# A change to a kernel

A Trainium2 kernel in raw Bass. Each change is traced through the code before it is run; then its result is given, and at the end why.

## The inputs

From the reference program:

~~~python
kernel_name = 'mk_conv_attn_hybrid_d2_conv_nchw128_1d9f73'
~~~

The reference program's inputs, by name, type and shape:

~~~text
x: float32 [4, 128, 64, 64]
L0_conv_pe: float32 [4096, 128]
L0_conv_norm_g: float32 [128]
L0_conv_norm_b: float32 [128]
L0_conv_conv1_w: float32 [128, 1, 3, 3]
L0_conv_conv1_b: float32 [128]
L0_conv_ca1_w: float32 [32, 128]
L0_conv_ca2_w: float32 [128, 32]
L0_conv_conv2_w: float32 [128, 1, 3, 3]
L0_conv_conv2_b: float32 [128]
L0_conv_head_w: float32 [1, 128]
L0_conv_head_b: float32 [1]
L0_conv_in_proj_w: float32 [512, 128]
L0_conv_conv1d_w: float32 [256, 4]
L0_conv_conv1d_b: float32 [256]
L0_conv_x_proj_w: float32 [40, 256]
L0_conv_dt_proj_w: float32 [256, 8]
L0_conv_dt_proj_b: float32 [256]
L0_conv_A_log: float32 [256, 16]
L0_conv_D: float32 [256]
L0_conv_out_proj_w: float32 [128, 256]
L1_attn_W_qkv: float32 [128, 384]
L1_attn_W_out: float32 [128, 128]
L1_attn_b_out: float32 [128]
L1_ffn_router_w: float32 [128, 8]
L1_ffn_router_b: float32 [8]
L1_ffn_expert_w: float32 [8, 128, 128]
L1_ffn_expert_b: float32 [8, 128]
~~~

## The kernel

This version passes the check below. Parts that the changes do not touch are left out, as marked.

~~~python
import numpy as np
import concourse.bass as bass
from concourse import mybir
from contextlib import ExitStack
F32, BF16, F16, I32 = mybir.dt.float32, mybir.dt.bfloat16, mybir.dt.float16, mybir.dt.int32
ALU, ACT, AX = mybir.AluOpType, mybir.ActivationFunctionType, mybir.AxisListType
B, C, H, W = 4, 128, 64, 64
L = H * W
PS = 4
NP_ = (H // PS) * (W // PS)
TT = NP_ // 128
OFF = PS * PS
NT = TT * OFF
DI, DS, DR, DC = 2 * C, 16, C // 16, 4
HD = DI // 128
CH = 512
NCH = L // CH
# ... lines 18 to 31 left out
class Kernel:
    def __init__(self, nc, ctx, ins, out, batches=B):
# ... lines 34 to 40 left out
        self.wz = sb("wz", [128, DI])
        self.wx = sb("wx", [128, DI])
        self.taps = sb("taps", [128, HD, DC])
        self.xpw = sb("xpw", [128, HD, 128])
# ... lines 45 to 89 left out
    def bank(self, n, cols=CH, at=0):
        return self.ps[:, n * CH + at:n * CH + at + cols]
# ... lines 92 to 102 left out
def setup(k):
# ... lines 104 to 115 left out
    pieces.append((k.wx[:, :], w["in_projT"][:, 0:DI]))
    pieces.append((k.wz[:, :], w["in_projT"][:, DI:2 * DI]))
# ... lines 118 to 127 left out
    for g in range(3):
        for h in range(HD):
            late.append((k.xpw[:, h, 32 * g:32 * g + 32], w["x_projT"][h * 128:(h + 1) * 128, DR:DR + 2 * DS]))
    for h in range(HD):
        late.append((k.xpw[:, h, 96:96 + DR], w["x_projT"][h * 128:(h + 1) * 128, 0:DR]))
# ... lines 133 to 137 left out
    with nc.Block() as block:
        @block.sync
        def _(sp):
            sp.sem_inc(k.sem("stored"), 32)
# ... lines 142 to 182 left out
        def _(dve):
            for t in (k.hwin[:, :], k.xpw[:, :, :], k.dtw[:, :], k.expb[:, :, :], k.small[:, :], k.routw[:, :]):
# ... lines 185 to 196 left out
def score_and_sort(k, b):
# ... lines 198 to 203 left out
    S = k.small
# ... lines 205 to 233 left out
    with nc.Block() as block:
# ... lines 235 to 244 left out
        def _(pool):
# ... lines 246 to 249 left out
            for t in range(TT):
                for y in range(PS):
                    pool.tensor_scalar(patch_tiles(xp, t, y), patch_order(x, t, y), gm, rstd, ALU.subtract, ALU.mult)\
                        .then_inc(k.sem("patches_ready"), 1)
        @block.vector
        def _(dve):
            step = Chain(dve, vch)
            for n in range(2):
                for t in range(PT):
                    dve.tensor_scalar(diag[:, n, t, :], k.ident[:, :], k.convw[:, n, t:t + 1], None, ALU.mult).then_inc(diag_s, 1)
# ... lines 260 to 263 left out
            dve.scalar_tensor_tensor(g2[:, 1:2], mv[:, 0:1], mv[:, 0:1], mv[:, 1:2], ALU.mult, ALU.add).then_inc(gn_in, 1)
            dve.wait_ge(gn_sum, 1)
            step(dve.tensor_copy(gm, k.bank(0, 1)))
            step(dve.tensor_tensor(t0, gm, gm, ALU.mult))
            step(dve.tensor_tensor(t0, k.bank(0, 1, 1), t0, ALU.subtract))
            dve.tensor_scalar(t0, t0, 1e-5, None, ALU.add).then_inc(gn_var, 1)
            dve.wait_ge(gn_std, 1)
            step(dve.reciprocal(rstd, rstd))
            step(dve.tensor_tensor(t1, rstd, rstd, ALU.mult))
            step(dve.tensor_tensor(t1, t1, t0, ALU.mult))
            step(dve.tensor_scalar(t1, t1, -0.5, 1.5, ALU.mult, ALU.add))
            step(dve.tensor_tensor(rstd, rstd, t1, ALU.mult))
            dve.wait_ge(border, 4)
            dve.tensor_scalar(inner[0], x.rearrange("p (h w) -> p h w", w=W), gm, rstd, ALU.subtract, ALU.mult).then_inc(xn, 1)
            def taps(i, g):
                dve.wait_ge(conv, NG * i + g + 1)
                for j in range(PT, 9):
                    if j > PT:
                        dve.wait_ge(taps_s, (NG * i + g) * (9 - PT) + (j - PT))
                    ins = dve.scalar_tensor_tensor(group(feat, g), tap(i, g, j), k.convw[:, i, j:j + 1],
                                                   group(k.ps, pair(i, g)) if j == PT else group(feat, g), ALU.mult, ALU.add)
# ... lines 285 to 290 left out
            step(dve.scalar_tensor_tensor(rows[1], rows[0], -1.0 / C, rows[0], ALU.mult, ALU.mult))
            dve.tensor_tensor(rows[1], k.bank(7), rows[1], ALU.add).then_inc(pv, 1)
# ... lines 293 to 295 left out
            dve.tensor_scalar(ctot, ctot, 1.0 / L, None, ALU.mult).then_inc(csm, 1)
# ... lines 297 to 302 left out
            for g in range(NT // 4):
                dve.wait_ge(tr, g + 1)
                dve.tensor_tensor(xt[:, g * CH:(g + 1) * CH], k.bank(token_bank[g]), pe_t[:, g * CH:(g + 1) * CH], ALU.add)\
# ... lines 306 to 313 left out
            dve.tensor_scalar(rs, tmv[:, :, 1], 1e-5, None, ALU.add).then_inc(xtr, 1)
            dve.wait_ge(sigs, 2)
            step(dve.tensor_scalar(rows[3], rows[3], 0.3, None, ALU.mult))
            step(dve.scalar_tensor_tensor(rows[4], rows[2], 0.7, rows[3], ALU.mult, ALU.add))
# ... lines 318 to 320 left out
            dve.scalar_tensor_tensor(bd, rows[0][:, 0:32].unsqueeze(1).broadcast_to([128, NCH, 32]), 1.0 / OFF,
                                     k.rowmask[:, :, :], ALU.mult, ALU.mult).then_inc(bd_s, 1)
            dve.wait_ge(std, 1)
            step(dve.reciprocal(rs, rs))
            for i in range(NT):
                dve.tensor_scalar(xt[:, i * 128:(i + 1) * 128], xt[:, i * 128:(i + 1) * 128], tmv[:, i, 0:1], rs[:, i:i + 1],
                                  ALU.subtract, ALU.mult).then_inc(nrm, 1)
            dve.wait_ge(bc, 1)
            step(dve.tensor_copy(smb, k.bank(3, NP_)))
            for t in range(TT):
                step(dve.scalar_tensor_tensor(junk[:, 0:128], smb[:, 128 * t:128 * t + 128], 1.0, k.ident[:, :],
                                              ALU.mult, ALU.mult, accum_out=colv[:, t:t + 1]))
                step(dve.scalar_tensor_tensor(junk, smb, colv[:, t:t + 1], k.lower[:, t, :], ALU.is_equal, ALU.mult))
                step(dve.scalar_tensor_tensor(junk, smb, colv[:, t:t + 1], junk, ALU.is_gt, ALU.add,
# ... lines 335 to 427 left out
            for o in range(0, OFF, 2):
                if o == OFF - 2:
                    pe.wait_ge(k.sem("permt_ready"), 1)
                for oo in (o, o + 1):
                    for t in range(TT):
                        last = pe.matmul(k.bank(o // 2, NP_, (oo % 2) * NP_), xt[:, (t * OFF + oo) * 128:(t * OFF + oo + 1) * 128],
                                         k.perm[:, t, :], start=t == 0, stop=t == TT - 1)
                last.then_inc(pmm, 1)
    k.clear()
XC_AT, SZ_AT, DBC_AT, XI_AT = 0, 8192, 16384, 20480
STEPS_AT = 33792
def halves(t):
    return t.rearrange("p (h n) -> p h n", h=HD)
class Steps:
    def __init__(self, k, dt_banks):
        self.k, self.dt_banks = k, dt_banks
        at = [STEPS_AT]
        def take(cols):
            at[0] += cols
            return k.at(at[0] - cols, cols)
        self.dt, self.u = [take(HD * CH) for _ in range(2)], [take(HD * CH) for _ in range(2)]
        self.ab, self.onep, self.rx = take(HD * CH), take(HD * CH), take(HD * CH)
        self.rest = self.onep[:, 0:CH]
        self.pieces = [take(CH // 2).bitcast(BF16) for _ in range(2)]
        self.end = at[0]
        self.dbc = k.at(DBC_AT, L)
        self.xc = k.at(XC_AT, HD * L).rearrange("p (h n) -> p h n", h=HD)
        (self.dt_mm, self.ab_s, self.e_s, self.w_s, self.q_s, self.ln_s, self.rx_s, self.l1_s, self.dt_s, self.hi_s, self.mid_s,
         self.r_s, self.pc_s) = (k.sem(n) for n in (
             "dt_mm", "dt_abs", "dt_exp", "dt_onep", "dt_rest", "dt_ln", "dt_relu", "log1p", "dt_ready", "high_ready",
             "middle_ready", "remainder", "pieces_ready"))
    def credit_first(self, eng):
        for s, n in ((self.dt_mm, HD), (self.ab_s, 2), (self.e_s, 1), (self.w_s, 1), (self.q_s, 1), (self.ln_s, 1), (self.rx_s, 2),
                     (self.l1_s, 1), (self.dt_s, 2), (self.hi_s, 1), (self.mid_s, 1), (self.r_s, 1), (self.pc_s, 1)):
            eng.sem_inc(s, n)
    def tensor_dt(self, pe, c, h):
        k = self.k
        pe.matmul(k.bank(self.dt_banks[h]), k.dtw[:, h * 128:(h + 1) * 128], self.dbc[:, cols_of(c)], start=True, stop=True)\
            .then_inc(self.dt_mm, 1)
    def scalar_abs(self, act, c, h):
        k = self.k
        act.wait_ge(self.dt_mm, c * HD + (h + 1))
        bank, bias = k.bank(self.dt_banks[h]), k.cols[:, C_DTB + h:C_DTB + h + 1]
        act.activation(halves(self.ab)[:, h, :], bank, ACT.Abs, bias=bias).then_inc(self.ab_s, 1)
        act.activation(halves(self.rx)[:, h, :], bank, ACT.Relu, bias=bias).then_inc(self.rx_s, 1)
    def scalar_exp(self, act, c):
        act.wait_ge(self.ab_s, c * 2 + 2)
        act.activation(self.ab, self.ab, ACT.Exp, scale=-1.0).then_inc(self.e_s, 1)
    def scalar_one_plus(self, act, c):
        act.wait_ge(self.e_s, c + 1)
        act.wait_ge(self.pc_s, c + 1)
        act.activation(self.onep, self.ab, ACT.Identity, bias=self.k.cols[:, C_ONE:C_ONE + 1]).then_inc(self.w_s, 1)
    def scalar_log(self, act, c):
        act.wait_ge(self.q_s, c + 1)
        act.activation(self.onep, self.onep, ACT.Ln).then_inc(self.ln_s, 1)
    def scalar_high(self, act, c, q):
        act.activation(self.pieces[q][0:96, :], self.dbc[0:96, cols_of(c)], ACT.Copy).then_inc(self.hi_s, 1)
    def scalar_middle(self, act, c, q):
        act.wait_ge(self.r_s, c + 1)
        act.activation(self.pieces[q][0:64, :], self.rest[0:64, :], ACT.Copy).then_inc(self.mid_s, 1)
    def vector_rounding(self, dve, c):
        dve.wait_ge(self.w_s, c + 1)
        dve.scalar_tensor_tensor(self.ab, self.onep, 1.0, self.ab, ALU.subtract, ALU.subtract).then_inc(self.q_s, 1)
    def pool_wait(self, pool, sem, value):
        pool.wait_ge(sem, value)
        pool.sem_inc(self.k.sem("pool_waits_met"), 1)
    def pool_remainder(self, pool, c, q):
        self.pool_wait(pool, self.hi_s, c + 1)
        pool.tensor_tensor(self.rest[0:64, :], self.dbc[0:64, cols_of(c)], self.pieces[q][0:64, :], ALU.subtract).then_inc(self.r_s, 1)
    def pool_low(self, pool, c, q):
        self.pool_wait(pool, self.mid_s, c + 1)
        pool.tensor_tensor(self.pieces[q][0:32, :], self.rest[0:32, :], self.pieces[q][0:32, :], ALU.subtract).then_inc(self.pc_s, 1)
    def pool_softplus(self, pool, c, q, part):
        if part == 0:
            self.pool_wait(pool, self.ln_s, c + 1)
            pool.tensor_tensor(self.onep, self.onep, self.ab, ALU.subtract).then_inc(self.l1_s, 1)
        if part == 1:
            self.pool_wait(pool, self.l1_s, c + 1)
            self.pool_wait(pool, self.rx_s, c * 2 + 2)
            pool.tensor_tensor(self.dt[q], self.onep, self.rx, ALU.add).then_inc(self.dt_s, 1)
# ... lines 508 to 515 stand in the diff
    sz = k.at(SZ_AT, HD * L).rearrange("p (h n) -> p h n", h=HD)
    dbc = k.at(DBC_AT, L)
    xi = k.at(XI_AT, HD * (DC - 1 + L)).rearrange("p (h n) -> p h n", h=HD)
    xi_mm, z_mm, xp_mm, xi_ev, z_ev, xp_ev, tap_s, xc_s = (k.sem(n) for n in (
        "xi_mm", "z_mm", "xproj_mm", "xi_ready", "z_ready", "dbc_ready", "taps_added", "xc_ready"))
    with nc.Block() as block:
        @block.tensor
# ... lines 523 to 557 stand in the diff
                    act.activation(xc[:, h, cols_of(c)], xc[:, h, cols_of(c)], ACT.Silu,
                                   bias=k.cols[:, C_CB + h:C_CB + h + 1]).then_inc(xc_s, 1)
# ... lines 560 to 601 stand in the diff
                        if t == 0:
                            dve.tensor_scalar(out, src, w, None, ALU.mult).then_inc(tap_s, 1)
                        else:
                            dve.wait_ge(tap_s, c * (HD * DC) + (HD * (t - 1) + h + 1))
# ... lines 606 to 626 stand in the diff
def scan(k):
    nc = k.nc
    B_BANK, C_BANK, DA_BANK, Y_BANK = 0, 1, 2, 6
    steps = Steps(k, (C_BANK, C_BANK))
    xc = steps.xc
    sz = k.at(SZ_AT, HD * L).rearrange("p (h n) -> p h n", h=HD)
    low = [k.at(a, HD * CH) for a in range(DBC_AT + L, STEPS_AT, HD * CH)]
    dbx, hb, g = low[0:2], low[2:6], low[6:10]
    cs = [low[10 + i // 2][:, (i % 2) * CH:(i % 2 + 1) * CH] for i in range(4)]
    assert steps.end <= ARENA
    dt, u, pieces, dt_s, rx_s, pc_s = steps.dt, steps.u, steps.pieces, steps.dt_s, steps.rx_s, steps.pc_s
    b_mm, c_mm, y_mm, da_s, dbx_s, sc_s, hl_s, hc_s, cs_s, fin_s = (k.sem(n) for n in (
        "b_mm", "c_mm", "y_mm", "da_ready", "dbx_ready", "scan_done", "hlast_saved", "hc_ready", "c_copied", "chunk_done"))
    def da(s, h):
        return k.bank(DA_BANK + HD * (s % 2) + h)
    def chunks(body, eng):
        for q in range(2):
            body(q, q, True)
        with eng.Fori(1, NCH // 2 - 1) as cc:
            for q in range(2):
                body(cc * 2 + q, q, True)
        body(NCH - 2, 0, True)
        body(NCH - 1, 1, False)
    def first(c):
        return isinstance(c, int) and c == 0
    with nc.Block() as block:
        @block.tensor
        def _(pe):
            def total(c, s):
                pe.wait_ge(hc_s, c * DS + (s + 5))
                if s == 0:
                    pe.wait_ge(fin_s, c + 1)
                    for h in range(HD):
                        pe.matmul(k.bank(Y_BANK + h), k.dmat[:, h, :], xc[:, h, cols_of(c)], start=True, stop=False)
                for h in range(HD):
                    last = pe.matmul(k.bank(Y_BANK + h), k.ident[:, :], halves(g[s % 4])[:, h, :], start=False, stop=s == DS - 1)
                last.then_inc(y_mm, 1)
            def body(c, q, more):
                pe.wait_ge(pc_s, c + 1)
                for s in range(DS):
                    n = c * DS + s
                    pe.wait_ge(dbx_s, n + 1)
                    pe.matmul(k.bank(B_BANK), k.sel[:, s, :], pieces[q], start=True, stop=True).then_inc(b_mm, 1)
                    pe.wait_ge(cs_s, n + 1)
                    if more and 1 <= s <= HD:
                        pe.wait_ge(rx_s, c * HD + (s + HD))
                    pe.matmul(k.bank(C_BANK), k.sel[:, DS + s, :], pieces[q], start=True, stop=True).then_inc(c_mm, 1)
                    if s >= 4:
                        total(c, s - 4)
                    elif not first(c):
                        total(c - 1, s - 4 + DS)
                    if more and s < HD:
                        pe.wait_ge(cs_s, n + 2)
                        steps.tensor_dt(pe, c + 1, s)
            chunks(body, pe)
            for s in range(DS - 4, DS):
                total(NCH - 1, s)
        @block.scalar
        def _(act):
            def body(c, q, more):
                act.wait_ge(dt_s, c * 2 + 1)
                for s in range(DS):
                    n = c * DS + s
                    for h in range(HD):
                        act.wait_ge(sc_s, c * (2 * DS) + (2 * s + h + 5))
                        act.activation(da(s, h), halves(dt[q])[:, h, :], ACT.Exp, scale=k.amat[:, h, s:s + 1]).then_inc(da_s, 1)
                    act.wait_ge(c_mm, n + 1)
                    act.wait_ge(hc_s, n + 1)
                    act.activation(cs[s % 4], k.bank(C_BANK), ACT.Copy).then_inc(cs_s, 1)
                    if more and s == 0:
                        steps.scalar_high(act, c + 1, 1 - q)
                    if more and s < HD:
                        steps.scalar_abs(act, c + 1, s)
                    if more and s == 2:
                        steps.scalar_exp(act, c + 1)
                    if more and s == 3:
                        steps.scalar_middle(act, c + 1, 1 - q)
                    if more and s == 7:
                        steps.scalar_one_plus(act, c + 1)
                    if more and s == 10:
                        steps.scalar_log(act, c + 1)
            chunks(body, act)
        @block.gpsimd
        def _(pool):
            def wait(sem, value):
                steps.pool_wait(pool, sem, value)
            def body(c, q, more):
                for s in range(DS):
                    wait(sc_s, c * (2 * DS) + (2 * s + 2 + 8))
                    pool.tensor_copy(k.hlast[:, s, :, :], halves(hb[s % 4])[:, :, CH - 1:CH]).then_inc(hl_s, 1)
                    wait(cs_s, c * DS + (s + 2))
                    wait(y_mm, c * DS + (s + 1))
                    pool.tensor_tensor(halves(g[s % 4]), halves(hb[s % 4]), cs[s % 4].unsqueeze(1).broadcast_to([128, HD, CH]),
                                       ALU.mult).then_inc(hc_s, 1)
                    if more and s == 0:
                        steps.pool_remainder(pool, c + 1, 1 - q)
                    if more and s == 5:
                        steps.pool_low(pool, c + 1, 1 - q)
                    if more and s in (10, 11, 12):
                        steps.pool_softplus(pool, c + 1, 1 - q, (10, 11, 12).index(s))
            pool.memset(k.hlast[:, :, :, :], 0.0).then_inc(k.sem("h_zero"), 1)
            pool.wait_ge(k.sem("h_zero"), 1)
            pool.sem_inc(hl_s, DS)
            pool.sem_inc(hc_s, 4)
            chunks(body, pool)
        @block.vector
        def _(dve):
            def inject(c, q, s):
                if s == 0:
                    dve.wait_ge(dt_s, c * 2 + 2)
                dve.wait_ge(b_mm, c * DS + (s + 1))
                dve.wait_ge(sc_s, c * (2 * DS) + (2 * s + 6))
                dve.tensor_tensor(halves(dbx[s % 2]), halves(u[q]), k.bank(B_BANK).unsqueeze(1).broadcast_to([128, HD, CH]),
                                  ALU.mult).then_inc(dbx_s, 1)
            def finish(c):
                dve.wait_ge(y_mm, c * DS + (DS + 4))
                dve.tensor_tensor(sz[:, :, cols_of(c)], k.bank(Y_BANK, 2 * CH).rearrange("p (h n) -> p h n", h=HD), sz[:, :, cols_of(c)],
                                  ALU.mult).then_inc(fin_s, 1)
            def body(c, q, more):
                inject(c, q, 0)
                for s in range(DS):
                    n = c * DS + s
                    dve.wait_ge(hl_s, n + (DS - 3))
                    dve.wait_ge(hc_s, n + 1)
                    dve.wait_ge(dbx_s, n + 2)
                    for h in range(HD):
                        dve.wait_ge(da_s, c * (2 * DS) + (2 * s + h + 1))
                        dve.tensor_tensor_scan(halves(hb[s % 4])[:, h, :], da(s, h), halves(dbx[s % 2])[:, h, :],
                                               k.hlast[:, s, h, :], ALU.mult, ALU.add).then_inc(sc_s, 1)
                        if h == 0 and s < DS - 1:
                            inject(c, q, s + 1)
                    if more and s == 8:
                        steps.vector_rounding(dve, c + 1)
                    if s == 2 and not first(c):
                        finish(c - 1)
            dve.sem_inc(dbx_s, 1)
            dve.sem_inc(cs_s, 1)
            dve.sem_inc(sc_s, 8)
            dve.sem_inc(fin_s, 1)
            dve.sem_inc(y_mm, 4)
            steps.credit_first(dve)
            chunks(body, dve)
# ... lines 769 to 771 left out
def unsort(k, b):
# ... lines 773 to 777 left out
    with nc.Block() as block:
# ... lines 779 to 810 left out
        def _(act):
            for g in range(0, NT // 4):
                act.wait_ge(o_mm, g + 1)
                act.activation(om[:, g * CH:(g + 1) * CH], k.bank(g), ACT.Copy).then_inc(o_ev, 1)
# ... lines 815 to 827 left out
def normalize(k, dve, act, tn_at, x_at, eps):
    x, tn = k.at(x_at, L), k.at(tn_at, L)
    S = k.small
# ... lines 831 to 841 left out
    dve.tensor_scalar(rs, mv[:, :, 1], eps, None, ALU.add).then_inc(var_s, 1)
# ... lines 843 to 845 left out
    for i in range(NT):
        dve.tensor_scalar(tn[:, i * 128:(i + 1) * 128], x[:, i * 128:(i + 1) * 128], mv[:, i, 0:1], rs[:, i:i + 1],
                          ALU.subtract, ALU.mult).then_inc(tn_s, 1)
# ... lines 849 to 851 left out
S_MV, S_SSQ, S_MAX, S_SC, S_U, S_PART, S_WARM = 0, 100, 102, 104, 106, 112, 149
# ... lines 853 to 859 left out
def qkv(k):
# ... lines 861 to 870 left out
    S = k.small
    ssq, mx, sc, u = (S[:, a:a + n] for a, n in ((S_SSQ, 2), (S_MAX, 2), (S_SC, 2), (S_U, 1)))
    part = S[:, S_PART:S_PART + 4 * NCH].rearrange("p (w m c) -> p w m c", w=2, m=2)
# ... lines 874 to 877 left out
    with nc.Block() as block:
# ... lines 879 to 908 left out
        def _(act):
# ... lines 910 to 913 left out
            for g in range(NG):
                act.wait_ge(tr, g + 1)
                act.activation(tnt[:, g * CH:(g + 1) * CH], k.bank(g), ACT.Copy).then_inc(tr_ev, 1)
            for m in (K_, Q_):
                for c in range(NCH):
                    act.wait_ge(mm, m * NCH + c + 1)
                    act.activation(full[m][:, c * CH:(c + 1) * CH], k.bank(c), ACT.Copy).then_inc(kept, 1)
                    act.activation(square[m][:, c * CH:(c + 1) * CH], k.bank(c), ACT.Square,
                                   accum_out=part[:, 0, m, c:c + 1]).then_inc(sq_s, 1)
# ... lines 923 to 925 left out
            for g in range(NG):
                act.wait_ge(vmm, g + 1)
                act.activation(v[:, g * CH:(g + 1) * CH], k.bank(g), ACT.Copy).then_inc(vev, 1)
            act.wait_ge(split_s, 3)
            for h in range(HEADS):
                act.wait_ge(q0_mm, h + 1)
                act.activation(qstack[:, h, 0:CH], k.bank(h), ACT.Copy).then_inc(k.sem("q0_stacked"), 1)
        @block.vector
        def _(dve):
            normalize(k, dve, None, TN_AT, T_AT, 1e-5)
            step = Chain(dve, k.sem("v_chain"))
            def split(m, a, b):
                step(dve.tensor_scalar(hi[m][:, a:b], full[m][:, a:b], sc[:, m:m + 1], None, ALU.mult))
                dve.scalar_tensor_tensor(lo[m][:, a:b], full[m][:, a:b], sc[:, m:m + 1], hi[m][:, a:b], ALU.mult, ALU.subtract)\
                    .then_inc(split_s, 1)
            for m in (K_, Q_):
                for c in range(NCH):
                    dve.wait_ge(sq_s, m * NCH + c + 1)
                    dve.reduce_max(part[:, 1, m, c:c + 1], square[m][:, c * CH:(c + 1) * CH], axis=AX.X).then_inc(k.sem("maxima"), 1)
                dve.wait_ge(k.sem("maxima"), (m + 1) * NCH)
                dve.reduce_sum(ssq[:, m:m + 1], part[:, 0, m, :], axis=AX.X).then_inc(ss_s, 1)
                step(dve.reduce_max(mx[:, m:m + 1], part[:, 1, m, :], axis=AX.X))
# ... lines 948 to 951 left out
                step(dve.scalar_tensor_tensor(x, x, s, s, ALU.mult, ALU.mult))
                step(dve.tensor_scalar(s, s, SPLIT, None, ALU.mult))
# ... lines 954 to 959 left out
            dve.tensor_tensor(u, mx[:, 0:1], mx[:, 1:2], ALU.mult).then_inc(root_s, 1)
# ... lines 961 to 970 left out
def attend(k):
# ... lines 972 to 985 left out
        before, p = (0, p + NPAIR) if p < 0 else (NA, p)
        return c * NA + (before + sum(i // 2 not in direct for i in range(p + 1)))
    def tensor(pe):
# ... lines 989 to 1007 left out
        def body(c, queries, first):
            for j in range(NJ):
                for a in range(2):
                    p = 2 * j + a
                    pe.wait_ge(exp_s, c * NPAIR + (p + (2 if p in (1, NPAIR - 1) else 1)))
                    for e in range(2):
                        h = 2 * a + e
                        for t in range(4):
                            last = pe.matmul(k.ps[32 * t:32 * t + 32, (2 * group[p] + e) * CH:(2 * group[p] + e + 1) * CH],
                                             ks[:, h, j * 128 + 32 * t:j * 128 + 32 * t + 32], queries[:, h, :],
                                             start=True, stop=True, tile_position=(0, 32 * t))
                    last.then_inc(s_mm, 1)
                    if p == 1 and not first:
                        weigh(c - 1, NJ - 1)
                    if p == 2 and not first:
                        finish(c - 1)
                if j in (3, 4):
                    weigh(c, 2 * j - 6)
                    weigh(c, 2 * j - 5)
                if j >= 5:
                    weigh(c, j - 1)
        def staged(c, i, n):
            pe.wait_ge(staged_s[i], n * 16)
            body(c, q_now[i], False)
        body(0, qs[:, :, 0:CH], True)
        with pe.Fori(0, NCH // 2 - 1) as cc:
# ... lines 1034 to 1038 left out
    def scalar(act):
        act.sem_inc(exp_s, 3)
        k.ready_table(act, ACT.Exp, 1)
        with act.Fori(0, NCH) as c:
# ... lines 1043 to 1047 left out
    def vector(dve):
        dve.sem_inc(pv_s, 4)
        dve.sem_inc(acc_s, NA)
        dve.sem_inc(norm_s, 1)
        with dve.Fori(0, NCH) as c:
            for p in range(NPAIR):
# ... lines 1054 to 1058 left out
                else:
                    dve.wait_ge(acc_s, summed(c, p) - 2)
                    dve.tensor_tensor(acc[p % 2], acc[p % 2], probs[p % 8], ALU.add).then_inc(acc_s, 1)
# ... lines 1062 to 1065 left out
            dve.tensor_tensor(ao[:, bass.ds(c * CH, CH)], k.bank(O), rl, ALU.mult).then_inc(norm_s, 1)
    return tensor, scalar, vector
def attend_guarded(k):
# ... lines 1069 to 1080 left out
    def tensor(pe):
# ... lines 1082 to 1089 left out
        with pe.Fori(0, NCH) as c:
# ... lines 1091 to 1118 left out
    def scalar(act):
        with act.Fori(0, NCH) as c:
# ... lines 1121 to 1123 left out
    def vector(dve):
        dve.sem_inc(mb_s, 1)
        dve.sem_inc(shift_s, 3)
        dve.sem_inc(pv_s, 2)
        dve.sem_inc(norm_s, 1)
        with dve.Fori(0, NCH) as c:
            for r in range(NR):
# ... lines 1131 to 1134 left out
                dve.tensor_scalar(diag, k.ident[:, :], mcol, None, ALU.mult).then_inc(diag_s, 1)
# ... lines 1136 to 1138 left out
            def add(p):
# ... lines 1140 to 1142 left out
                else:
                    dve.wait_ge(acc_s, c * NPAIR + (p - 1))
                    dve.tensor_tensor(acc[p % 2], acc[p % 2], probs[p % 4], ALU.add).then_inc(acc_s, 1)
            for p in range(NPAIR):
# ... lines 1147 to 1151 left out
                dve.tensor_tensor(probs[p % 4].rearrange("p (e n) -> p e n", e=2),
                                  k.bank(2 * (p % 3), 2 * CH).rearrange("p (e n) -> p e n", e=2),
                                  mb[:, 2 * a:2 * a + 2, :], ALU.subtract).then_inc(shift_s, 1)
                if p >= 1:
                    add(p - 1)
            add(NPAIR - 1)
# ... lines 1158 to 1161 left out
            dve.tensor_tensor(ao[:, bass.ds(c * CH, CH)], k.bank(O), rl, ALU.mult).then_inc(norm_s, 1)
            dve.wait_ge(norm_s, c + 2)
    return tensor, scalar, vector
def attention_out(k):
# ... lines 1166 to 1168 left out
    with nc.Block() as block:
        @block.tensor
        def _(pe):
            for c in range(NCH):
                pe.matmul(k.bank(c), k.wout[:, :], ao[:, cols_of(c)], start=True, stop=True).then_inc(o_mm, 1)
# ... lines 1174 to 1180 left out
        def _(act):
            for c in range(NCH):
                act.wait_ge(o_mm, c + 1)
                act.activation(ot[:, cols_of(c)], k.bank(c), ACT.Identity, bias=k.cols[:, C_BO:C_BO + 1]).then_inc(o_ev, 1)
        @block.vector
        def _(dve):
            for g in range(NT // 4):
                dve.wait_ge(t_mm, g + 1)
                dve.tensor_tensor(t1[:, g * CH:(g + 1) * CH], t1[:, g * CH:(g + 1) * CH], k.bank(g), ALU.add).then_inc(t_s, 1)
# ... lines 1190 to 1192 left out
def attention(k):
    guarded, bounded = attend_guarded(k), attend(k)
    with k.nc.Block() as block:
        @block.sync
        def _(sp):
# ... lines 1198 to 1201 left out
            for c in range(1, NCH):
                if c >= 3:
                    sp.wait_ge(k.sem("scores_mm"), (c - 1) * 2 * (L // 128))
                sp.dma_start(staged_queries(k)[c % 2], qs[:, :, cols_of(c)]).then_inc(staged_s[c % 2], 16)
# ... lines 1206 to 1233 left out
def ffn(k, b):
# ... lines 1235 to 1255 left out
        before = HE + NE * (step - 1)
# ... lines 1257 to 1259 left out
    with nc.Block() as block:
        @block.tensor
        def _(pe):
# ... lines 1263 to 1267 left out
            for a in range(2):
                pe.wait_ge(tr_ev, 4 * a + 4)
                for q in range(4):
                    last = pe.matmul(k.bank(a)[32 * q:32 * q + 32, :], k.routw[:, :], tnt[:, cols_of(4 * a + q)],
# ... lines 1272 to 1309 left out
        def _(act):
            normalize(k, None, act, TN_AT, T_AT, 1e-5)
            for g in range(NG):
                act.wait_ge(tr, g + 1)
                act.activation(tnt[:, g * CH:(g + 1) * CH], k.bank(g), ACT.Copy).then_inc(tr_ev, 1)
            for a in range(2):
                act.wait_ge(k.sem("logits_t"), a + 1)
                act.activation(lt[:, a * CH:(a + 1) * CH], k.bank(a), ACT.Copy).then_inc(k.sem("logits_kept"), 1)
# ... lines 1318 to 1320 left out
            act.activation(gt, k.bank(0, 2 * CH), ACT.Copy).then_inc(gte, 1)
            for g in range(NG):
                act.wait_ge(fm, g + 1)
                act.activation(patch_order(img, g // PS, g % PS), k.bank(FINAL_BANK + g % 2).rearrange("p (x h w) -> p x h w", x=PS, w=W // PS),
                               ACT.Copy).then_inc(fe, 1)
# ... lines 1326 to 1329 left out
        def _(dve):
# ... lines 1331 to 1338 left out
            step(dve.tensor_tensor(tmp, tmp, k.rtb[:, :].unsqueeze(1).broadcast_to([128, NT, NE]), ALU.add))
            step(dve.reduce_max(m1, tmp, axis=AX.X))
            dve.tensor_tensor(tmp, tmp, spread(m1), ALU.subtract).then_inc(lc, 1)
            dve.wait_ge(ex_s, 1)
            order = k.rank8[:, :].unsqueeze(1).broadcast_to([128, NT, NE])
            def first_max(src, top, onehot):
                step(dve.reduce_max(top, src, axis=AX.X))
                step(dve.tensor_tensor(c1, src, spread(top), ALU.is_equal))
                step(dve.tensor_tensor(c1, c1, order, ALU.mult))
# ... lines 1348 to 1350 left out
            step(dve.scalar_tensor_tensor(e2, oh1, -4.0, ex, ALU.mult, ALU.add))
            first_max(e2, m2, oh2)
            step(dve.tensor_tensor(den, m1, m2, ALU.add))
            step(dve.reciprocal(den, den))
            step(dve.tensor_tensor(gate, oh1, oh2, ALU.add))
            step(dve.tensor_tensor(gate, gate, ex, ALU.mult))
            step(dve.tensor_tensor(gate, gate, spread(den), ALU.mult))
            dve.wait_ge(gz, 1)
            dve.tensor_copy(gpad[:, :, 0:NE], gate).then_inc(gp, 1)
            def add_expert(i, hb, e):
# ... lines 1361 to 1365 left out
                dve.scalar_tensor_tensor(tile, k.bank(expert_bank(i, hb), C, e * C), gate[:, i, hb * HE + e:hb * HE + e + 1], tile,
                                         ALU.mult, ALU.add).then_inc(added, 1)
# ... lines 1368 to 1383 left out
def program(nc, ins, out):
    with ExitStack() as ctx:
        k = Kernel(nc, ctx, ins, out)
        setup(k)
        with nc.Fori(0, B) as b:
# ... lines 1389 to 1417 left out
~~~

## The check

Each version is built for the chip and then run in the instruction-level simulator with its race detector on. The run must end, and the outputs must be finite and agree with the reference within bounds. A version can fail by a data race, a semaphore race, a deadlock, NaN or inf, wrong values, a read of memory that it has not written, or a refusal by the build. The simulator fills memory that was never written with NaN and refuses most reads of bytes that still belong to an earlier tile.

## Change 1, to the kernel above

~~~diff
--- before.py
+++ after.py
@@ -508,8 +508,17 @@
         if part == 2:
             self.pool_wait(pool, self.dt_s, c * 2 + 1)
             pool.tensor_tensor(halves(self.u[q]), halves(self.dt[q]), self.xc[:, :, cols_of(c)], ALU.mult).then_inc(self.dt_s, 1)
+    def vector_softplus(self, dve, c, q):
+        dve.wait_ge(self.ln_s, c + 1)
+        dve.tensor_tensor(self.onep, self.onep, self.ab, ALU.subtract).then_inc(self.l1_s, 1)
+        dve.wait_ge(self.l1_s, c + 1)
+        dve.wait_ge(self.rx_s, c * 2 + 2)
+        dve.tensor_tensor(self.dt[q], self.onep, self.rx, ALU.add).then_inc(self.dt_s, 1)
+        dve.wait_ge(self.dt_s, c * 2 + 1)
+        dve.tensor_tensor(halves(self.u[q]), halves(self.dt[q]), self.xc[:, :, cols_of(c)], ALU.mult).then_inc(self.dt_s, 1)
 def project(k):
-    steps = Steps(k, (5, 6))
+    XI_BANK, Z_BANK, XP_BANK, DT_BANK = 0, 4, 6, 7
+    steps = Steps(k, (DT_BANK, DT_BANK))
     nc = k.nc
     x1 = k.at(X1_AT, L)
     xc = k.at(XC_AT, HD * L).rearrange("p (h n) -> p h n", h=HD)
@@ -523,35 +532,44 @@
         def _(pe):
             def xproj(c):
                 pe.wait_ge(xc_s, c * HD + HD)
-                pe.wait_ge(xp_ev, c + 1)
+                if c >= 1:
+                    pe.wait_ge(xp_ev, c)
                 for h in range(HD):
-                    last = pe.matmul(k.bank(4), k.xpw[:, h, :], xc[:, h, cols_of(c)], start=h == 0, stop=h == HD - 1)
+                    last = pe.matmul(k.bank(XP_BANK), k.xpw[:, h, :], xc[:, h, cols_of(c)], start=h == 0, stop=h == HD - 1)
                 last.then_inc(xp_mm, 1)
-            def inproj(c):
+            def inproj_x(c):
                 for h in range(HD):
-                    pe.wait_ge(xi_ev, c * HD + (h + 1))
-                    pe.matmul(k.bank(h), k.wx[:, h * 128:(h + 1) * 128], x1[:, cols_of(c)], start=True, stop=True).then_inc(xi_mm, 1)
+                    if c >= 2:
+                        pe.wait_ge(xi_ev, (c - 2) * HD + h + 1)
+                    pe.matmul(k.bank(XI_BANK + HD * (c % 2) + h), k.wx[:, h * 128:(h + 1) * 128], x1[:, cols_of(c)],
+                              start=True, stop=True).then_inc(xi_mm, 1)
+            def inproj_z(c):
                 for h in range(HD):
-                    pe.wait_ge(z_ev, c * HD + (h + 1))
-                    pe.matmul(k.bank(2 + h), k.wz[:, h * 128:(h + 1) * 128], x1[:, cols_of(c)], start=True, stop=True).then_inc(z_mm, 1)
-            inproj(0)
-            for c in range(1, 4):
-                inproj(c)
-                xproj(c - 1)
-                if c == 2:
-                    pe.wait_ge(xp_ev, 2)
+                    if c >= 1:
+                        pe.wait_ge(z_ev, (c - 1) * HD + h + 1)
+                    pe.matmul(k.bank(Z_BANK + h), k.wz[:, h * 128:(h + 1) * 128], x1[:, cols_of(c)], start=True, stop=True).then_inc(z_mm, 1)
+            inproj_x(0)
+            inproj_x(1)
+            inproj_z(0)
+            for c in range(2, NCH):
+                inproj_x(c)
+                if c == 5:
+                    pe.wait_ge(xp_ev, 1)
                     for h in range(HD):
+                        if h:
+                            pe.wait_ge(steps.rx_s, h)
                         steps.tensor_dt(pe, 0, h)
-            with pe.Fori(4, NCH) as c:
-                inproj(c)
-                xproj(c - 1)
+                inproj_z(c - 1)
+                xproj(c - 2)
+            inproj_z(NCH - 1)
+            xproj(NCH - 2)
             xproj(NCH - 1)
         @block.scalar
         def _(act):
             def keep_xi(c):
                 for h in range(HD):
                     act.wait_ge(xi_mm, c * HD + (h + 1))
-                    act.activation(xi[:, h, cols_of(c, CH, DC - 1)], k.bank(h), ACT.Copy).then_inc(xi_ev, 1)
+                    act.activation(xi[:, h, cols_of(c, CH, DC - 1)], k.bank(XI_BANK + HD * (c % 2) + h), ACT.Copy).then_inc(xi_ev, 1)
             def silu_x(c):
                 for h in range(HD):
                     act.wait_ge(tap_s, c * (HD * DC) + (HD * (DC - 1) + h + 1))
@@ -560,42 +578,47 @@
             def silu_z(c):
                 for h in range(HD):
                     act.wait_ge(z_mm, c * HD + (h + 1))
-                    act.activation(sz[:, h, cols_of(c)], k.bank(2 + h), ACT.Silu).then_inc(z_ev, 1)
+                    act.activation(sz[:, h, cols_of(c)], k.bank(Z_BANK + h), ACT.Silu).then_inc(z_ev, 1)
             def keep_dbc(c):
                 act.wait_ge(xp_mm, c + 1)
-                act.activation(dbc[:, cols_of(c)], k.bank(4), ACT.Copy).then_inc(xp_ev, 1)
-            for s, n in ((xi_ev, HD), (z_ev, HD), (xp_ev, 1)):
-                act.sem_inc(s, n)
-            def body(c):
-                keep_xi(c)
-                silu_x(c - 1)
-                silu_z(c)
-                keep_dbc(c - 1)
+                act.activation(dbc[:, cols_of(c)], k.bank(XP_BANK), ACT.Copy).then_inc(xp_ev, 1)
             keep_xi(0)
+            keep_xi(1)
             silu_z(0)
-            body(1)
-            act.wait_ge(xp_ev, 2)
+            keep_xi(2)
+            silu_x(0)
+            silu_z(1)
+            keep_xi(3)
+            keep_dbc(0)
+            silu_x(1)
+            silu_z(2)
+            keep_xi(4)
+            keep_dbc(1)
+            silu_x(2)
+            silu_z(3)
+            keep_xi(5)
+            act.wait_ge(xp_ev, 1)
             steps.scalar_high(act, 0, 0)
-            body(2)
-            steps.scalar_middle(act, 0, 0)
-            body(3)
             k.ready_table(act, ACT.Exp, 1)
             for h in range(HD):
                 steps.scalar_abs(act, 0, h)
+            steps.scalar_middle(act, 0, 0)
             steps.scalar_exp(act, 0)
             steps.scalar_one_plus(act, 0)
+            steps.scalar_log(act, 0)
             k.ready_table(act, ACT.Silu, 2)
-            with act.Fori(4, NCH - 2) as c:
-                body(c)
-            steps.scalar_log(act, 0)
-            body(NCH - 2)
-            body(NCH - 1)
-            silu_x(NCH - 1)
+            for c in range(3, NCH):
+                keep_dbc(c - 1)
+                silu_x(c)
+                if c < NCH - 1:
+                    silu_z(c + 1)
+                if c + 3 < NCH:
+                    keep_xi(c + 3)
             keep_dbc(NCH - 1)
         @block.vector
         def _(dve):
             def convolve(c):
-                dve.wait_ge(xi_ev, c * HD + (2 * HD))
+                dve.wait_ge(xi_ev, c * HD + HD)
                 for t in range(DC):
                     for h in range(HD):
                         src, w, out = xi[:, h, cols_of(c, CH, t)], k.taps[:, h, t:t + 1], xc[:, h, cols_of(c)]
@@ -606,21 +629,17 @@
                             dve.scalar_tensor_tensor(out, src, w, out, ALU.mult, ALU.add).then_inc(tap_s, 1)
             dve.memset(xi[:, :, 0:DC - 1], 0.0).then_inc(k.sem("xi_pad"), 1)
             dve.wait_ge(k.sem("xi_pad"), 1)
-            with dve.Fori(0, 5) as c:
+            for c in range(NCH):
                 convolve(c)
-            steps.vector_rounding(dve, 0)
-            with dve.Fori(5, NCH) as c:
-                convolve(c)
+                if c == 5:
+                    steps.vector_rounding(dve, 0)
+            steps.vector_softplus(dve, 0, 0)
         @block.gpsimd
         def _(pool):
             for p in steps.pieces:
                 pool.memset(p[96:128, :], 0.0).then_inc(k.sem("p_zero"), 1)
             steps.pool_remainder(pool, 0, 0)
             steps.pool_low(pool, 0, 0)
-            for part in range(3):
-                if part == 2:
-                    steps.pool_wait(pool, xc_s, HD)
-                steps.pool_softplus(pool, 0, 0, part)
     k.clear()
 def cols_of(c, n=CH, at=0):
     return slice(c * n + at, (c + 1) * n + at) if isinstance(c, int) else bass.ds(c * n + at, n)
~~~

### Trace

1. The diff in order.
 - `vector_softplus` is new: onep, ab, rx, dt[q], u[q], xc; semaphores ln_s, l1_s, rx_s, dt_s.
 - Banks: XI 0-3 (pair by `c % 2`), Z 4-5, XP 6, DT 7 for both halves.
 - PE: the credit-based waits become explicit (`c - 2`, `c - 1`); `inproj` is split into x and z; `tensor_dt` moves to c == 5; the loop is unrolled.
 - ACT: the credits are gone, `keep_xi` runs ahead, and the dt work for chunk 0 runs in one stretch after `keep_xi(5)`.
 - DVE: the `convolve` wait drops by HD, rounding follows chunk 5, softplus comes last.
 - Pool: the softplus parts and its `xc_s` wait are removed.

2. Do the waits without credits count right? `keep_xi` gives xi_ev two increments per chunk, so `convolve(0)` waits for 2, `convolve(3)` for 8 and `convolve(7)` for 16, the exact total. Taps of chunk c read columns c*512 to c*512+514, written by `keep_xi(c-1)` and `keep_xi(c)`. The pad is covered by `xi_pad`. The removed `sem_inc` credits match the removed offset HD.

3. XI banks. `inproj_x(2)` rewrites banks 0 and 1 after xi_ev 1 and 2; `inproj_x(3)` rewrites 2 and 3 after 3 and 4; `inproj_x(7)` waits for 11 and 12, which are chunk 5, the last user of banks 2 and 3. ACT reads `XI_BANK + HD * (c % 2) + h`, the same bank. Each bank is drained before its reuse.

4. Z and XP. `inproj_z(1)` waits for z_ev 1 and 2, `inproj_z(7)` for 13 and 14. `xproj(c)` waits for `xp_ev` c, so `keep_dbc(c-1)` has read bank 6; it also waits for xc_s 2c+2, so both halves of xc exist. Nothing else uses bank 6, so its two-matmul group is not interrupted.

5. DT bank 7 serves both halves. Does `tensor_dt(0, 1)` overwrite what ACT still reads? It waits for `rx_s` 1, which the h=0 `Relu` increments. The `Abs` read of that bank is earlier on ACT, whose queue the Trainium skill's PSUM page calls strict FIFO. That page also notes that a trailing sequencer nop is no completion signal; here the increment is on the engine instruction itself. Scan protects its shared C_BANK by the same `rx_s` count. ACT's h=1 work waits for dt_mm 2. The reuse is ordered.

6. Can PE and ACT block each other? First trips on ACT: `keep_xi(0)`, `keep_xi(1)`, `silu_z(0)` need the three opening PE calls, whose c>=2 and c>=1 waits are skipped. `keep_xi(2)` needs xi_mm 6, from PE c=2, whose xi_ev waits are 1 and 2. `silu_x(0)` needs `convolve(0)`. `silu_z(1)` needs `inproj_z(1)`, after z_ev 2. `keep_xi(3)` needs PE past `xproj(0)`, whose xc_s 2 is already given. `keep_dbc(0)` follows.
 PE c=4: `inproj_x(4)` needs xi_ev 5 and 6; `inproj_z(3)` needs z_ev 5 and 6, from `silu_z(2)`; `xproj(2)` needs xc_s 6 and xp_ev 2, from `silu_x(2)` and `keep_dbc(1)`, both before `keep_xi(5)` on ACT. `keep_xi(4)` itself needs only PE past `xproj(1)`: xc_s 4 and xp_ev 1, both earlier on ACT. No cycle here.

7. The dt stretch. PE at c=5 issues `inproj_x(5)` (xi_ev 7 and 8 from `keep_xi(3)`), then dt h=0; ACT passes `keep_xi(5)`, `scalar_high`, and abs/relu h=0; PE gets rx_s 1 and issues h=1. `scalar_middle` waits for r_s, from Pool after hi_s. `scalar_one_plus` waits for e_s 1 and pc_s 1, from `pool_low` after mid_s. `scalar_log` waits for q_s 1 from DVE, whose rounding comes after `convolve(5)`; that needs xi_ev 12, already given by `keep_xi(5)`. Had rounding followed chunk 6, ACT would hold `keep_xi(6)` behind the log; `if c == 5` avoids it. DVE's w_s wait depends on ACT, Pool and PE work that needs no later chunk.

8. The tail. ACT trip c=3: `keep_dbc(2)`, `silu_x(3)`, `silu_z(4)` (PE c=5, `inproj_z(4)`), `keep_xi(6)`; PE reaches c=6 after `xproj(3)`, needing xc_s 8 and xp_ev 3, both given. Trip 4: `silu_z(5)` needs z_ev 10 on PE; `keep_xi(7)` needs `xproj(4)` passed: xc_s 10, xp_ev 4, given. Trip 5: `silu_z(6)` needs z_ev 12. Trip 6: `keep_dbc(5)` needs `xproj(5)`: xc_s 12, xp_ev 5; `silu_z(7)` needs PE past c=7, with z_ev 14. Trip 7: `keep_dbc(6)` and `silu_x(7)`; finally `xproj(7)` waits for xc_s 16 and xp_ev 7. Every chunk appears once in each list: `keep_xi` 0-7, `silu_x` 0-7, `silu_z` 0-7, `keep_dbc` 0-7.

9. Aliased scratch: `rest` is `onep[:, 0:CH]`. Pool's remainder writes it after hi_s; middle reads it after r_s; `pool_low` reads it and increments pc_s; only then does one_plus overwrite it. ACT's abs work touches ab and rx, so moving middle after it touches nothing shared. Exp rewrites ab after ab_s 2. Rounding reads onep and rewrites ab before the log, by q_s.

10. Softplus on DVE. The subtract waits for ln_s 1; the log waited on q_s, so DVE's own earlier write of ab has landed. The add waits for l1_s 1 and rx_s 2. The product waits for dt_s 1, so dt has landed; DVE is its only incrementer in this block, and the last one brings it to 2. The VectorE page warns that its DRAIN does not make a same-engine read safe; each dependent pair here has a semaphore wait.

11. The removed `pool_wait(pool, xc_s, HD)`: who now orders u's read of xc chunk 0 after `silu_x(0)`? PE's `xproj(0)` waits for xc_s 2, then raises xp_mm; ACT's `keep_dbc(0)` waits for that and raises xp_ev; ACT waits for `xp_ev` 1 before the dt work that leads to ln_s; DVE waits for ln_s. The chain passes through completion semaphores and does not rest on ACT's order alone. Closed.

12. Operands: the DVE tensor_tensor calls are fp32 SBUF operands starting at partition 0, so the quadrant hang condition does not arise. dt[0], u[0] and pieces[0] are the slots scan reads at q=0, across the block end. The bodies of `ready_table` and `clear` are left out; the calls keep arguments 1 then 2 in order.

13. Weighing: no fault survives. The riskiest access is the read of xc in `vector_softplus` without its old wait, closed by `pe.wait_ge(xc_s, c * HD + HD)` through xp_mm and xp_ev to ln_s. Next is bank 7, closed by `pe.wait_ge(steps.rx_s, h)`. The forecast is that the version passes.

Verdict before the run: it passes the check (chance of passing: 88 in 100).

### Result

The version passed the check. It also gave the right result on a Trainium2 chip.

## Why change 1 passed

A near version deadlocked:

~~~text
DeadlockException: Deadlock detected!
simulate(): machine quiescent with 29 timeline(s) still parked — deadlock:
  core 0 I-1051: parked on SemWait { wait: SyncWait { sync_type: semaphore, id: 155, ant_name: Some("pieces_ready"), wait_mode: sem_ge_imm, wait_value: Some(1), wait_reg: None }, receive_overhead_ns: 8 }
  core 0 I-1209: parked on SemWait { wait: SyncWait { sync_type: semaphore, id: 146, ant_name: Some("dt_onep"), wait_mode: sem_ge_imm, wait_value: Some(1), wait_reg: None }, receive_overhead_ns: 7 }
[cut]
~~~

From that version to this one:

~~~diff
--- before.py
+++ after.py
@@ -603,7 +603,7 @@
             for h in range(HD):
                 steps.scalar_abs(act, 0, h)
+            steps.scalar_middle(act, 0, 0)
             steps.scalar_exp(act, 0)
             steps.scalar_one_plus(act, 0)
-            steps.scalar_middle(act, 0, 0)
             steps.scalar_log(act, 0)
             k.ready_table(act, ACT.Silu, 2)
~~~

The fragile place is the dt stretch on ACT for chunk 0, where ACT and Pool hand the pieces of `dbc` back and forth and DVE waits for the outcome. `scalar_one_plus` has `act.wait_ge(self.pc_s, c + 1)`. In this block only `pool_low` raises `pc_s`, and it first waits for `mid_s`, which only `scalar_middle` raises. Both scalar steps sit on ACT, which the Trainium skill's PSUM page calls strict FIFO, so `steps.scalar_middle(act, 0, 0)` must be issued before `steps.scalar_one_plus(act, 0)`. Here it is, just ahead of `scalar_exp`. Before the change it also came first, between `body(2)` and `body(3)`.

The near version differs only in placing `scalar_middle` after `scalar_one_plus`. ACT then waits for `pc_s` 1 while the step that leads to it stands behind that wait. The message fits: I-1051 waits for `pieces_ready` 1, likely `scalar_one_plus`; I-1209 waits for `dt_onep` 1, likely `vector_rounding` on DVE, held up in turn. The message names no engine.

The deciding rule comes from the code: `rest` is `onep[:, 0:CH]`, so the `pc_s` wait must stay, because it keeps `scalar_one_plus` off `rest` until Pool has read it. The move is sound because `scalar_middle` needs only `r_s`, which Pool raises after `scalar_high`, issued earlier on ACT. The chip run also gave the right result.

The trace in hindsight. Step 7 decided it: it follows `scalar_middle` to `r_s`, then `scalar_one_plus` to "pc_s 1, from `pool_low` after mid_s", in the order the code issues them. It never asks what the opposite order would do; the near version answers that. Step 9 adds the reason for the wait, the shared `rest` bytes. Step 13 ranked the xc read and bank 7 above this ordering, though the one line that the near version moves touches neither. The passing run agrees with the closings on bank 7, the removed `xc_s` wait and the tail counts, for the simulated schedule. Step 12 names `ready_table` and `clear` as left out, so the verdict rested on their unseen bodies behaving as before.

To carry over. When steps are regrouped on one in-order engine, follow each cross-engine wait back to its producers and check that none of them depends on a step issued later on that same engine.
